# Rescheduling the first chunk of the ternary FFN kernel: weight-sum split between engines, spread-out threshold and quantise steps, and earlier output scales

A Trainium2 kernel in raw Bass, reviewed for correctness before it was run.

## The reference

~~~python
import numpy as np
import jax
import jax.numpy as jnp
def _softmax(x, axis=-1):
    return jax.nn.softmax(x, axis=axis)
def _gelu(x):
    return jax.nn.gelu(x, approximate=True)
def _silu(x):
    return jax.nn.silu(x)
def _sigmoid(x):
    return jax.nn.sigmoid(x)
def _layernorm(x, axis=-1, eps=1e-05):
    m = jnp.mean(x, axis=axis, keepdims=True)
    v = jnp.var(x, axis=axis, keepdims=True)
    return (x - m) / jnp.sqrt(v + eps)
def _scatter_add(tgt, idx, src, axis=0):
    return tgt.at[idx].add(src)
def _segment_sum(src, seg, n):
    return jax.ops.segment_sum(src, seg, n)
kernel_name = 'mk_adaln_ffn_d1_seqx_r4_18b7fc'
def setup_inputs(seed: int=0):
    np.random.seed(seed)
    _w = jnp.asarray
    def _rec_inputs():
        import jax
        import jax.numpy as jnp
        _rk = jax.random.key(seed)
        x = -0.000125 + 0.9999 * jax.random.normal(jax.random.fold_in(_rk, 1), (64, 64, 1024), jnp.float32)
        _lenS = 64 - jax.random.randint(jax.random.fold_in(_rk, 7), (64,), 0, max(1, 64 // 4) + 1, jnp.int32)
        _lenS2 = 64 - jax.random.randint(jax.random.fold_in(_rk, 8), (64,), 0, max(1, 64 // 4) + 1, jnp.int32)
        cond_128 = 0.0061147 + 1.02565 * jax.random.normal(jax.random.fold_in(_rk, 11), (64, 128), jnp.float32)
        return (x, cond_128)
    x, cond_128 = _rec_inputs()
    def _L0_cond_setup():
        import jax, jax.numpy as jnp
        import numpy as np
        K = 8
        T = 1.0
        D_EMBD = 128
        IN_C = 64
        OUT_C = 64
        BS = 32
        H = 1024
        HID = 128
        key = jax.random.key(seed)
        ks = jax.random.split(key, 10)
        s = lambda fan_in: 1.0 / np.sqrt(fan_in)
        return {'x': jax.random.normal(ks[0], (BS, IN_C, H), dtype=jnp.float32), 'embedding': jax.random.normal(ks[1], (BS, D_EMBD), dtype=jnp.float32), 'W0': jax.random.normal(ks[2], (D_EMBD, HID), dtype=jnp.float32) * s(D_EMBD), 'b0': jnp.zeros((HID,), dtype=jnp.float32), 'W1': jax.random.normal(ks[3], (HID, HID), dtype=jnp.float32) * s(HID), 'b1': jnp.zeros((HID,), dtype=jnp.float32), 'W2': jax.random.normal(ks[4], (HID, K), dtype=jnp.float32) * s(HID), 'b2': jnp.zeros((K,), dtype=jnp.float32), 'weight': jax.random.normal(ks[5], (K, OUT_C, IN_C, 1), dtype=jnp.float32) * s(IN_C), 'bias_k': jax.random.normal(ks[6], (K, OUT_C), dtype=jnp.float32) * 0.1}
    _L0_cond_all = _L0_cond_setup()
    _L0_cond_in = {k: v for k, v in _L0_cond_all.items() if k in ('W0', 'b0', 'W1', 'b1', 'W2', 'b2', 'weight', 'bias_k')}
    del _L0_cond_all
    def _L0_ffn_setup():
        import jax, jax.numpy as jnp
        import numpy as np
        EPS = 1e-05
        def _bitlinear(x, w):
            scale = jnp.mean(jnp.abs(w))
            q = jnp.round(jnp.clip(w / (scale + EPS), -1.0, 1.0))
            deq = q * scale
            return x @ deq.T
        key = jax.random.key(seed)
        k1, k2, k3, k4 = jax.random.split(key, 4)
        B, S, H, I = (4, 512, 1024, 2752)
        return {'hidden_states': jax.random.normal(k1, (B, S, H), dtype=jnp.float32), 'w_gate': jax.random.normal(k2, (I, H), dtype=jnp.float32) * 0.02, 'w_up': jax.random.normal(k3, (I, H), dtype=jnp.float32) * 0.02, 'w_down': jax.random.normal(k4, (H, I), dtype=jnp.float32) * 0.02}
    _L0_ffn_all = _L0_ffn_setup()
    _L0_ffn_in = {k: v for k, v in _L0_ffn_all.items() if k in ('w_gate', 'w_up', 'w_down')}
    del _L0_ffn_all
    return {'x': x, 'cond_128': cond_128, 'L0_cond_W0': _L0_cond_in['W0'], 'L0_cond_b0': _L0_cond_in['b0'], 'L0_cond_W1': _L0_cond_in['W1'], 'L0_cond_b1': _L0_cond_in['b1'], 'L0_cond_W2': _L0_cond_in['W2'], 'L0_cond_b2': _L0_cond_in['b2'], 'L0_cond_weight': _L0_cond_in['weight'], 'L0_cond_bias_k': _L0_cond_in['bias_k'], 'L0_ffn_w_gate': _L0_ffn_in['w_gate'], 'L0_ffn_w_up': _L0_ffn_in['w_up'], 'L0_ffn_w_down': _L0_ffn_in['w_down']}
def reference(x, cond_128, L0_cond_W0, L0_cond_b0, L0_cond_W1, L0_cond_b1, L0_cond_W2, L0_cond_b2, L0_cond_weight, L0_cond_bias_k, L0_ffn_w_gate, L0_ffn_w_up, L0_ffn_w_down):
    import jax
    import jax.numpy as jnp
    def _L0_cond_ref(x, embedding, W0, b0, W1, b1, W2, b2, weight, bias_k):
        import jax, jax.numpy as jnp
        import numpy as np
        K = 8
        T = 1.0
        D_EMBD = 128
        IN_C = 64
        OUT_C = 64
        BS = 32
        H = 1024
        HID = 128
        h = jax.nn.gelu(embedding @ W0 + b0, approximate=False)
        h = jax.nn.gelu(h @ W1 + b1, approximate=False)
        att = jax.nn.softmax((h @ W2 + b2) / T, axis=-1)
        agg_w = jnp.einsum('bk,koi->boi', att, weight[..., 0])
        agg_b = att @ bias_k
        out = jnp.einsum('boi,bih->boh', agg_w, x) + agg_b[:, :, None]
        return out
    def _L0_ffn_ref(hidden_states, w_gate, w_up, w_down):
        import jax, jax.numpy as jnp
        import numpy as np
        EPS = 1e-05
        def _bitlinear(x, w):
            scale = jnp.mean(jnp.abs(w))
            q = jnp.round(jnp.clip(w / (scale + EPS), -1.0, 1.0))
            deq = q * scale
            return x @ deq.T
        gate = _bitlinear(hidden_states, w_gate)
        up = _bitlinear(hidden_states, w_up)
        inter = gate * up
        out = _bitlinear(inter, w_down)
        return out
    x = x + _L0_ffn_ref(_L0_cond_ref(x, cond_128, L0_cond_W0, L0_cond_b0, L0_cond_W1, L0_cond_b1, L0_cond_W2, L0_cond_b2, L0_cond_weight, L0_cond_bias_k), L0_ffn_w_gate, L0_ffn_w_up, L0_ffn_w_down)
    return x
_drawn_inputs = setup_inputs
def setup_inputs(seed=0):
    import zlib
    import numpy as np
    out = dict(_drawn_inputs(seed))
    spreads = {'L0_cond_b0': (0.0, 0.8), 'L0_cond_b1': (0.0, 2.0), 'L0_cond_b2': (0.0, 2.0)}
    factors = {'cond_128': 7.162,
     'L0_cond_W0': 6.831,
     'L0_cond_W1': 6.348,
     'L0_cond_W2': 6.016,
     'L0_cond_weight': 2.848,
     'L0_cond_bias_k': 8.0,
     'L0_ffn_w_gate': 2.936,
     'L0_ffn_w_up': 2.809,
     'L0_ffn_w_down': 2.813}
    for name, (base, spread) in spreads.items():
        noise = np.random.default_rng([zlib.crc32(name.encode()), seed]).standard_normal(out[name].shape)
        drawn = base * np.exp(spread * noise) if base else spread * noise
        out[name] = jnp.asarray(drawn.astype(out[name].dtype))
    for name, factor in factors.items():
        out[name] = (out[name] * factor).astype(out[name].dtype)
    return out
~~~

## The kernel before

This version passed the check below.

Parts that the change does not touch are left out, as marked.

~~~python
import concourse.bass as bass
from concourse import mybir
from contextlib import ExitStack
def adaln_ternary_ffn(nc: bass.Bass, x, cond, w0, b0, w1, b1, w2, b2, wk, bias_k, w_gate, w_up, w_down, out):
    f32, bf16, f16, f8, i32 = (mybir.dt.float32, mybir.dt.bfloat16, mybir.dt.float16,
                               mybir.dt.float8e4, mybir.dt.int32)
    ALU, ACT, AX = mybir.AluOpType, mybir.ActivationFunctionType, mybir.AxisListType
    P = 128
    B, C, H = x.shape
    F = w_gate.shape[0]
    NK = wk.shape[0]
    EPS = 1e-5
    TOK = 512
    NT = TOK // P
    NC = B * C // TOK
    BC = TOK // C
    KH = H // P
    FT = F // P
    FR = F - FT * P
    assert FR == 64 and C == 64
    GU = 2 * FT + 1
    UP = FT + 1
    HB = H // TOK
    DN = NT * HB
    OO = P // NK
    OG = C // OO
    CT = 1024
    DP = -(-F // CT)
    L1_LOG = 14
    PROD = 2.0 ** -15
    EXPONENT = 0x7F800000
    NG, ND = FT + 1, KH * DP
    NQ = 2 * NG + ND
    tiles = []
    for w, order in ((w_gate, range(NG)), (w_up, [FT, *range(FT)])):
        for f in order:
            rows = min(P, F - f * P)
            tiles.append((w[f * P:f * P + rows, :], rows, H))
    for r in range(KH):
        for m in range(DP):
            cols = min(CT, F - m * CT)
            tiles.append((w_down[r * P:(r + 1) * P, m * CT:m * CT + cols], P, cols))
    SLOTS = ([("xr", t) for t in range(4)] + [("raw", 0)], [("wd", i) for i in range(5)],
             [("wu", i) for i in range(5)], [("inter", i) for i in range(3, 10)], [("ys", i) for i in range(4)])
    base, wd, wu, it, yy = SLOTS
    loads = []
    loads += [(n, True, True, s) for n, s in enumerate(wd + base + it + wu)]
    loads += [(NG + m, True, False, s) for m, s in zip((19, 20, 21), wd)]
    held = wd[3:] + base + wd[:3] + yy + [("prod", 0)] + it[3:]
    loads += [(NG + m, True, True, s) for m, s in zip([*range(4, 19), *range(4)], held)]
    loads += [(NG + m, False, True, s) for m, s in zip((19, 20, 21), held)]
    HOLD = 9
    loads += [(2 * NG + n, True, False, (base[1:] + wd[:3])[i % 7]) for i, n in enumerate(range(HOLD, ND))]
    last = yy + [base[4], base[3], base[1], base[2], base[0]]
    loads += [(2 * NG + n, True, True, s) for n, s in enumerate(last)]
    loads += [(2 * NG + n, False, True, last[(n - HOLD) % HOLD]) for n in range(HOLD, ND)]
    def hidden(n):
        return n if n < NG else (n - 1) % NG
    summed = [e for e, (n, s, _, _) in enumerate(loads) if s]
    q_load = {n: e for e, (n, _, q, _) in enumerate(loads) if q}
    assert len(summed) == NQ and sorted(q_load) == list(range(NQ))
    SCD = 3
    SUM_DVE = (0, 1, 7, 10, 17, 19, 21)
    on_act = [i not in SUM_DVE if i < NG else i % 4 != 1 if i < 2 * NG else
              i % 3 != 1 if i < 2 * NG + 12 else i % 3 == 1 for i in range(NQ)]
    def sum_count(i):
        return on_act[i], sum(on_act[k] == on_act[i] for k in range(i + 1))
    order0 = [("T", 0)]
    nt, ns = 1, NG
    def extend(what, first, count):
        order0.extend((what, first + i) for i in range(count))
        return first + count
    for f in range(FT):
        order0.append(("G", f))
        if f < 11:
            ns = extend("S", ns, 1 if f == 0 else 3 if f == 9 else 2)
        if f == 10:
            order0.append(("M", 1))
        elif f == 11:
            order0.append(("W", 1))
        nt = extend("T", nt, 1 if f == 10 else 0 if f == 11 else 2)
        if f >= 15:
            ns = extend("S", ns, 2)
    for u in range(UP):
        order0.append(("U", u))
        ns = extend("S", ns, min(4, NQ - ns))
        if u == 2:
            order0.append(("M", 2))
        if u == 3:
            order0.append(("W", 2))
        nt = extend("T", nt, min(1 if u < 4 else 1 + u % 2, (2 * NG if u < 4 else NQ) - nt))
    assert nt == NQ and ns == NQ
    ctx = ExitStack()
    with ctx:
        def sb(name, shape, dt):
            return ctx.enter_context(nc.sbuf_tensor(name, shape, dt))
        def sem(name):
            return ctx.enter_context(nc.semaphore(name))
        wgT = sb("wgT", [P, KH, FT * P], f8)
        wuT = sb("wuT", [P, KH, FT * P], f8)
        wrT = sb("wrT", [P, KH, 2 * FR], f8)
        wdT = sb("wdT", [P, FT + 1, H], f8)
        inter = sb("inter", [P, FT, TOK], f32)
        inter_r = sb("inter_r", [P, TOK], f16)
        yp = sb("yp", [P, KH, 2, TOK], f16)
        ys = sb("ys", [P, KH, TOK], f32)
        xa = sb("xa", [P, NT, H], f32)
        xr = sb("xr", [P, NT, H], f32)
        aT = sb("aT", [P, B // 2, C], f32)
        ablk = sb("ablk", [P, NT, P], f32)
        bprod = sb("bprod", [NK, TOK], f32)
        bbc = sb("bbc", [P, TOK], f32)
        prod = sb("prod", [P, 2, TOK], f32)
        g_r = sb("g_r", [P, TOK], f32)
        hi_r = sb("hi_r", [P, TOK], f16)
        ab = sb("ab", [P, 2, TOK], bf16)
        l1 = sb("l1", [P, TOK], bf16)
        p2 = sb("p2", [P, TOK], f32)
        p2b = l1[0:1, :]
        scl = bbc
        raw5 = sb("raw5", [P, CT], f32)
        NM = 4
        msk = sb("msk", [P, NM, CT], f8)
        gts = [ab[:, :, :].rearrange("p a n -> p (a n)"), bbc[:, :].bitcast(bf16)]
        junk = msk[:, :, :].rearrange("p m n -> p (m n)").bitcast(bf16)
        identb = sb("identb", [P, P], bf16)
        onesb = sb("onesb", [P, P], bf16)
        ones = sb("ones", [P, P], f32)
        attT = sb("attT", [NK, B], f32)
        biask = sb("biask", [NK, C], f32)
        wsum = sb("wsum", [P, ND], f32)
        tot = sb("tot", [P, 3], f32)
        mean = sb("mean", [P, 3], f32)
        thr = sb("thr", [P, 3], f32)
        nthr = sb("nthr", [P, 3], f32)
        kk = sb("kk", [P, 3], f32)
        p2t = sb("p2t", [P, NT], f32)
        osc = sb("osc", [P, NT], f32)
        def slot(which, i):
            if which == "xr":
                return xr[:, i, :]
            if which == "raw":
                return raw5[:, :]
            if which == "prod":
                return prod[:, :, :].rearrange("p a n -> p (a n)")
            if which == "inter":
                return inter[:, 2 * i:2 * i + 2, :].rearrange("p a n -> p (a n)")
            if which == "ys":
                return ys[:, 2 * i:2 * i + 2, :].rearrange("p a n -> p (a n)")
            w = {"wu": wuT, "wd": wdT}[which][:, :, :].rearrange("p a n -> p (a n)")
            return w[:, i * 4 * CT:(i + 1) * 4 * CT].bitcast(f32)
        def raw(e):
            n, _, _, s = loads[e]
            return slot(*s)[0:tiles[n][1], 0:tiles[n][2]]
        def part(f, i):
            return inter[:, f, :].bitcast(f16)[:, i * TOK:(i + 1) * TOK]
        def early(n):
            return inter[:, n, :]
        w0_sb, w1_sb = early(0)[:, 0:P], early(0)[:, P:2 * P]
        w2_sb = early(0)[:, 2 * P:2 * P + NK]
        b0_sb, b1_sb = early(0)[:, 272:273], early(0)[:, 273:274]
        b2_sb = early(0)[0:B, 280:280 + NK]
        lg = early(0)[0:B, 290:290 + NK]
        ex = early(0)[0:B, 300:300 + NK]
# ... lines 165 to 184 left out
        ps = [ctx.enter_context(nc.psum_tensor(f"ps{i}", [P, TOK], f32)) for i in range(8)]
        GUB, DNB, YB = ps[0:4], ps[4:6], ps[6:8]
        psb = [p[:, :].bitcast(bf16) for p in ps]
        ps8 = [p[:, :].bitcast(f8) for p in ps]
        def quantised(n):
            rows, cols = tiles[n][1:]
            src, buf = raw(q_load[n]), msk[0:rows, n % NM, :]
            both = cols // (2 * P) * 2 * P
            parts = [(src[:, 0:both].rearrange("p (i c) -> p i c", i=2),
# ... lines 194 to 253 left out
        s_o = sem("s_o")
        s_kk = sem("s_kk")
        s_turn_pe, s_turn_pool = sem("s_turn_pe"), sem("s_turn_pool")
        s_st = [sem(f"s_st{t}") for t in range(NT)]
# ... lines 258 to 261 left out
        def _(sp):
            small = {
                1: (s_cond, ((cond_sb, cond), (w0_sb, w0), (b0_sb, b0[:, None]))),
                2: (s_cond2, ((w1_sb, w1), (b1_sb, b1[:, None]), (w2_sb, w2),
                              (b2_sb, b2[None, :].broadcast_to([B, NK])))),
                3: (s_cond3, ((biask[:, :], bias_k),
                              (wk_sb[:, :, 0, :], wk.rearrange("k (a g) i z -> (k a) g (i z)", g=OG)),
# ... lines 269 to 278 left out
            for e, (n, _, _, s) in enumerate(loads):
# ... lines 280 to 284 left out
                if s in last_in:
                    n0, _, quant, _ = loads[last_in[s]]
                    if quant:
                        sp.wait_ge(s_q, n0 + 1)
                    else:
                        act, count = sum_count(summed.index(last_in[s]))
                        sp.wait_ge(s_sum_act if act else s_sum_dve, count)
                elif s[0] == "ys":
                    sp.wait_ge(s_yhi, KH)
# ... lines 294 to 312 left out
        def _(pool):
# ... lines 314 to 323 left out
            def next_chunk(c):
                nc.gpsimd.tensor_tensor(
                    bprod[:, :].rearrange("k (b o) -> k b o", o=C),
                    attT[:, bass.ds(c * BC, BC)].unsqueeze(2).broadcast_to([NK, BC, C]),
                    biask[:, :].unsqueeze(1).broadcast_to([NK, BC, C]), ALU.mult).then_inc(s_bprod, 1)
                if isinstance(c, int) and c == 0:
                    return
                for h in range(2):
                    pool.wait_ge(s_bprod if h == 0 else s_ablk, c + 1 if h == 0 else 2 * c + 1)
                    pool.sem_inc(s_turn_pool, 1)
                    block_diagonal(nc.gpsimd, c, h)
# ... lines 335 to 338 left out
            for k in range(SCD, KH):
                nc.gpsimd.tensor_tensor(ys[:, k, :], ys[:, k, :], scl[:, :], ALU.mult).then_inc(s_yscp, 1)
            for n in range(1, NQ, 2):
                m = min(n // NG, 2)
                raw_arrived(pool, q_load[n])
# ... lines 344 to 350 left out
                nc.gpsimd.tensor_scalar(gts[n // 2 % 2][0:rows, 0:cols], raw(q_load[n]),
                                        thr[0:rows, m:m + 1], None, ALU.is_gt).then_inc(s_gt, 1)
            def chunk(c):
                pool.wait_ge(s_y, KH * c + KH)
# ... lines 355 to 361 left out
        def _(pe):
# ... lines 363 to 387 left out
            def agg_b(c):
# ... lines 389 to 391 left out
                mm(YB[1][:, :], ones[0:NK, :], bprod[:, :]).then_inc(s_bb, 1)
            def conv(c, k):
                if k == 0:
                    pe.wait_ge(s_x, 16 * (c + 1))
# ... lines 396 to 411 left out
            def total(m):
                pe.wait_ge(s_tot, m + 1)
                pe.wait_ge(s_sum_act, sum(on_act[:(NG, 2 * NG, NQ)[m]]))
                if m == 0:
                    pe.wait_ge(s_pos, 1)
                else:
                    pe.wait_ge(s_mean, m)
                mm(YB[0][:, 0:1], ones[:, :], tot[:, m:m + 1]).then_inc(s_totm, 1)
            def transpose(n):
# ... lines 421 to 426 left out
                width = both + cols % (2 * P)
                buf = msk[0:rows, n % NM, :].bitcast(bf16)
                for q in range(0, width, P):
                    w = min(P, width - q)
# ... lines 431 to 435 left out
            def group(c, j):
                if j < 4:
                    if isinstance(c, int) and c == 0:
                        pe.wait_ge(s_aggv, 2 * (OG + j + 1))
                    else:
                        pe.wait_ge(s_uv, UP * c)
                elif j - 4 < FT:
                    pe.wait_ge(s_gv, FT * c + j - 3)
                else:
                    pe.wait_ge(s_uv, UP * c + j - 3 - FT)
                waited(c)
                for k in range(KH):
# ... lines 448 to 452 left out
                    elif j == FT:
                        w = wrT[:, k, :]
                    else:
                        w = wuT[:, k, (j - UP) * P:(j - UP + 1) * P]
                    for i in range(2):
                        last = mm(GUB[j % 4][:, :], w, yp[:, k, i, :], start=(k + i == 0), stop=(k == KH - 1 and i == 1))
                last.then_inc(s_gu, 1)
            def down(c, d):
# ... lines 461 to 463 left out
                elif isinstance(c, int) and c == 0:
                    pe.wait_ge(s_te, NQ)
                else:
                    pe.wait_ge(s_o, DN * c)
                cols = slice(n * TOK, (n + 1) * TOK)
                if d == 0:
                    pe.wait_ge(s_ulo, UP * c + 1)
                waited(c)
                mm(DNB[d % 2][:, :], inter_r[:, t * P:(t + 1) * P], wdT[:, FT, cols], start=True, stop=False)
                for f in range(FT):
                    if d == 0:
                        pe.wait_ge(s_ulo, UP * c + f + 2)
                        waited(c)
                    for i in range(2):
# ... lines 478 to 488 left out
            for k in range(KH):
                conv(0, k)
                if k % 2:
                    agg_w(1, k // 2)
            norms(0)
            norms_T(0)
            total(0)
            for what, n in order0:
                if what == "T":
                    transpose(n)
                elif what == "W":
                    total(n)
                elif what == "G":
                    if n == 0:
                        pe.wait_ge(s_te, 1)
                    else:
                        pe.wait_ge(s_te, n + 1)
                    group(0, n)
                elif what == "U":
                    pe.wait_ge(s_te, NG + n + 1)
                    group(0, FT + n)
                    if n == UP - 3:
                        agg_b(1)
            for k in range(KH):
                conv(1, k)
            downs(0, True)
            def chunk(c, more):
                for j in range(GU):
                    group(c, j)
                    if more and j == UP + 9:
                        agg_b(c + 1)
                    if more and j - UP - 11 in range(KH):
                        conv(c + 1, j - UP - 11)
                downs(c, more)
            with pe.Fori(1, NC - 1) as c:
# ... lines 524 to 526 left out
        def _(act):
# ... lines 528 to 534 left out
            def hi_y(c, k):
                if isinstance(c, int) and c == 0 and k >= SCD:
                    act.wait_ge(s_yscp, k - SCD + 1)
                else:
                    act.wait_ge(s_ysc, KH * c + k + 1 - (0 if isinstance(c, int) and c == 0 else KH - SCD))
                nc.scalar.copy(yp[:, k, 0, :], ys[:, k, :]).then_inc(s_yhi, 1)
            def residual(c, t):
                act.wait_ge(s_x, 16 * (c + 1))
                if isinstance(c, int) and c == 0:
                    act.wait_ge(s_q, 1 + max(n for n, e in q_load.items() if loads[e][3] == ("xr", t)))
                else:
                    act.wait_ge(s_st[t], 16 * HB * c)
                nc.scalar.copy(xr[:, t, :], xa[:, t, :]).then_inc(s_xr, 1)
            def raw_sum(i):
                e = summed[i]
                n = loads[e][0]
                rows, col = tiles[n][1], hidden(n) if n < 2 * NG else n - 2 * NG
                if i == NG or i == 2 * NG:
                    act.wait_ge(s_tot, i // NG)
                raw_arrived(act, e)
                a, bufs = sum_count(i)[1], 2 if i < NG else 1
                if a > bufs:
                    act.wait_ge(s_sum_act, a - bufs)
                dst = junk[:, a % 2 * CT:(a % 2 + 1) * CT] if i < NG else g_r[:, :].bitcast(bf16)
                nc.scalar.activation(dst[0:rows, 0:tiles[n][2]], raw(e), ACT.Abs,
                                     accum_out=wsum[0:rows, col:col + 1]).then_inc(s_sum_act, 1)
            act.wait_ge(s_pe, 2)
            nc.scalar.activation(h1, ps[1][:, 0:B], ACT.Gelu, bias=b0_sb).then_inc(s_ca, 1)
            act.wait_ge(s_pe, 3)
            nc.scalar.activation(h2, ps[2][:, 0:B], ACT.Gelu, bias=b1_sb).then_inc(s_ca, 1)
            act.wait_ge(s_cv, 3)
            nc.scalar.activation(ex, lg, ACT.Exp, bias=nmx, accum_out=esum).then_inc(s_ca, 1)
            for n in (2, 3):
                raw_sum(n)
            def copy_T(n):
                act.wait_ge(s_t, n + 1)
                bank = ps8[4 + n % 2]
                pairs = bank[:, 0:KH * P].rearrange("p (q f i) -> p i q f", f=P, i=2)
                def blocks(dst):
                    return dst.rearrange("p (i q) f -> p i q f", i=2)
                if n < 2 * NG:
                    f = hidden(n)
                    if f < FT:
                        dst = (wgT, wuT)[n // NG][:, :, f * P:(f + 1) * P]
                    else:
                        dst = wrT[:, :, (n // NG) * FR:(n // NG + 1) * FR]
                    rows = tiles[n][1]
                    nc.scalar.copy(blocks(dst), pairs[:, :, :, 0:rows], saturate=False).then_inc(s_te, 1)
                    return
                r, m = divmod(n - 2 * NG, DP)
                f0, nf = m * (CT // P), min(CT // P, FT - m * (CT // P))
                last = nc.scalar.copy(blocks(wdT[:, f0:f0 + nf // 2 * 2, r * P:(r + 1) * P]),
                                      pairs[:, :, 0:nf // 2, :], saturate=False)
                if f0 + nf == FT:
                    nc.scalar.copy(wdT[:, FT - 1, r * P:(r + 1) * P], pairs[:, 0, nf // 2, :], saturate=False)
                    for h in range(2):
                        last = nc.scalar.copy(wdT[h * FR:(h + 1) * FR, FT, r * P:(r + 1) * P],
                                              pairs[0:FR, 0, nf // 2 + 1, :], saturate=False)
                last.then_inc(s_te, 1)
            for k, n in enumerate((4, 5, 6, 8, 9, 11, 12, 13)):
                raw_sum(n)
                magnitudes(0, k)
            for n, tiles_y in ((14, ()), (15, ()), (16, (0, 1)), (18, (2, 3, 4)), (20, (5, 6, 7))):
                raw_sum(n)
                for k in tiles_y:
                    hi_y(0, k)
            copy_T(0)
            def gate(c, f):
                act.wait_ge(s_gu, GU * c + f + 1)
                if f == 0 and not (isinstance(c, int) and c == 0):
                    act.wait_ge(s_dn, DN * c)
                if isinstance(c, int) and c == 0:
                    for n, e in q_load.items():
                        if loads[e][3] == ("inter", f // 2):
                            act.wait_ge(s_q, n + 1)
                nc.scalar.copy(inter[:, f, :], GUB[f % 4][:, :]).then_inc(s_gv, 1)
            def up(c, u):
                if u == 0:
                    act.wait_ge(s_gu, GU * c + FT + 1)
                    if isinstance(c, int) and c == 0:
                        before = [n for what, n in order0[:order0.index(("U", 0))] if what == "S"]
                        act.wait_ge(s_sum_act, sum(on_act[:max(before) + 1]))
                    nc.scalar.copy(g_r[C:P, :], GUB[FT % 4][0:C, :]).then_inc(s_gr, 1)
                    act.wait_ge(s_uv, UP * c + 1)
                    nc.scalar.copy(hi_r[C:P, :], prod[C:P, 0, :]).then_inc(s_hir, 1)
                    nc.scalar.copy(inter_r[0:C, :], prod[C:P, 0, :]).then_inc(s_uhi, 1)
                else:
                    act.wait_ge(s_uv, UP * c + u + 1)
                    nc.scalar.copy(part(u - 1, 0), prod[:, u % 2, :]).then_inc(s_uhi, 1)
            for what, n in order0:
                if what == "T" and n:
                    copy_T(n)
                elif what == "G":
                    gate(0, n)
                elif what == "U":
                    up(0, n)
                    if n - 15 in range(NT):
                        residual(0, n - 15)
                elif what == "S" and on_act[n]:
                    raw_sum(n)
            for k in range(KH):
                magnitudes(1, k)
            for k in range(KH):
                hi_y(1, k)
            def chunk(c, more):
                for f in range(FT):
                    gate(c, f)
                    if f - 4 in range(NT):
                        residual(c, f - 4)
                for u in range(UP):
                    up(c, u)
                    if more and u - 12 in range(KH):
# ... lines 647 to 654 left out
        def _(dve):
            V = nc.vector
            def raw_sum(i):
                e = summed[i]
                n = loads[e][0]
                rows, col = tiles[n][1], hidden(n) if n < 2 * NG else n - 2 * NG
                raw_arrived(dve, e)
                V.tensor_reduce(wsum[0:rows, col:col + 1], raw(e), AX.X, ALU.add,
# ... lines 663 to 671 left out
            dve.wait_ge(s_cv, 4)
            V.tensor_scalar(att, ex, rsum, None, ALU.mult).then_inc(s_cv, 1)
            V.tensor_reduce(mask, ident.rearrange("p (k o) -> p o k", o=OO), AX.X, ALU.add).then_inc(s_cv, 1)
            dve.wait_ge(s_cv, 5)
# ... lines 676 to 682 left out
            for h in range(2):
                V.tensor_tensor(attd[:, h, :, :],
                                attrT[:, h * B // 2:(h + 1) * B // 2].unsqueeze(1).broadcast_to([P, OO, B // 2]),
                                mask.unsqueeze(2).broadcast_to([P, OO, B // 2]), ALU.mult).then_inc(s_cv, 1)
            for g in range(OG):
                dve.wait_ge(s_agg, g + 1)
                agg_copy(0, g)
                if g < 2:
                    raw_sum(g)
            dve.wait_ge(s_aggv, 2 * OG)
            for h in range(2):
                block_diagonal(V, 0, h)
            def agg_b(c):
                dve.wait_ge(s_bb, c + 1)
                V.tensor_copy(bbc[:, :], YB[1][:, :]).then_inc(s_bbv, 1)
            def conv(c, k):
                dve.wait_ge(s_y, KH * c + k + 1)
                if k == 0:
# ... lines 701 to 709 left out
            def add_l1(c, k):
                dve.wait_ge(s_abs, KH * c + k + 1)
                if k == 0:
                    if not (isinstance(c, int) and c == 0):
                        dve.wait_ge(s_norm, c)
                    V.tensor_copy(l1[:, :], ab[:, 0, :]).then_inc(s_l1, 1)
                else:
                    dve.wait_ge(s_l1, KH * c + k)
                    V.tensor_tensor(l1[:, :], l1[:, :], ab[:, k % 2, :], ALU.add).then_inc(s_l1, 1)
            def scales(c):
                dve.wait_ge(s_norm, c + 1)
                V.tensor_scalar(p2[:, :], YB[0][:, :], 2.0 ** -60, None, ALU.max).then_inc(s_pos, 1)
                dve.wait_ge(s_pos, c + 1)
                V.tensor_scalar(p2[:, :].bitcast(i32), p2[:, :].bitcast(i32), EXPONENT, None,
                                ALU.bitwise_and).then_inc(s_p2, 1)
                dve.wait_ge(s_p2, c + 1)
                V.tensor_scalar(scl[:, :].bitcast(i32), p2[:, :].bitcast(i32), -1.0,
                                float((2 * 127 + L1_LOG) << 23), ALU.mult, ALU.add).then_inc(s_scl, 1)
                V.tensor_copy(p2b[:, :], p2[0:1, :]).then_inc(s_p2b, 1)
                dve.wait_ge(s_scl, c + 1)
            def scale_y(c, k):
                V.tensor_tensor(ys[:, k, :], ys[:, k, :], scl[:, :], ALU.mult).then_inc(s_ysc, 1)
            def split_y(c, k):
                dve.wait_ge(s_yhi, KH * c + k + 1)
                V.tensor_tensor(yp[:, k, 1, :], ys[:, k, :], yp[:, k, 0, :], ALU.subtract).then_inc(s_ylo, 1)
            def out_scales(c):
                dve.wait_ge(s_p2T, c + 1)
                V.tensor_copy(p2t[:, :], YB[1][:, 0:NT]).then_inc(s_p2v, 1)
            def out_scales2(c):
                dve.wait_ge(s_p2v, c + 1)
                dve.wait_ge(s_kk, 3)
                V.scalar_tensor_tensor(osc[:, :], p2t[:, :], kk[:, 2:3], p2t[:, :],
                                       ALU.mult, ALU.mult).then_inc(s_osc, 1)
            def partition_sums(m, n):
                i = (NG, 2 * NG, NQ)[m]
                dve.wait_ge(s_sum_act, sum(on_act[:i]))
                dve.wait_ge(s_sum_dve, i - sum(on_act[:i]))
                V.tensor_reduce(tot[:, m:m + 1], wsum[:, 0:n], AX.X, ALU.add).then_inc(s_tot, 1)
            def threshold(m):
                dve.wait_ge(s_totm, m + 1)
                V.tensor_scalar(mean[:, m:m + 1], YB[0][:, 0:1], 1.0 / (F * H), None, ALU.mult).then_inc(s_mean, 1)
                dve.wait_ge(s_mean, m + 1)
                V.tensor_scalar(nthr[:, m:m + 1], mean[:, m:m + 1], EPS, -0.5, ALU.add, ALU.mult)
                V.tensor_scalar(thr[:, m:m + 1], mean[:, m:m + 1], EPS, 0.5, ALU.add, ALU.mult).then_inc(s_thr, 1)
                dve.wait_ge(s_thr, m + 1)
            def quantise(n):
                m, e = min(n // NG, 2), q_load[n]
                rows = tiles[n][1]
                if n % 2 == 0:
                    raw_arrived(dve, e)
                    if n >= NM:
                        dve.wait_ge(s_t, n - NM + 1)
                    for src, gt, _ in quantised(n):
                        last = V.tensor_scalar(gt, src, thr[0:rows, m:m + 1], None, ALU.is_gt, saturate=False)
                    last.then_inc(s_gtv, 1)
                    dve.wait_ge(s_gtv, n // 2 + 1)
                else:
                    dve.wait_ge(s_gt, (n + 1) // 2)
                    if n >= NM:
                        dve.wait_ge(s_t, n - NM + 1)
                for src, gt, dst in quantised(n):
                    last = V.scalar_tensor_tensor(dst, src, nthr[0:rows, m:m + 1], gt, ALU.is_lt, ALU.subtract,
                                                  saturate=False)
                last.then_inc(s_q, 1)
            def product(c, u):
                dve.wait_ge(s_gu, GU * c + FT + u + 1)
                if u >= 2:
                    dve.wait_ge(s_uhi, UP * c + u - 1)
                    dve.wait_ge(s_ulo, UP * c + u - 1)
                elif not (isinstance(c, int) and c == 0):
                    dve.wait_ge(s_uhi, UP * c)
                    dve.wait_ge(s_ulo, UP * c)
                bank = GUB[(FT + u) % 4]
                if u == 0:
                    dve.wait_ge(s_gr, c + 1)
                    V.scalar_tensor_tensor(prod[C:P, 0, :], bank[C:P, :], PROD, g_r[C:P, :],
                                           ALU.mult, ALU.mult).then_inc(s_uv, 1)
                else:
                    dve.wait_ge(s_gv, FT * c + u)
                    V.scalar_tensor_tensor(prod[:, u % 2, :], bank[:, :], PROD, inter[:, u - 1, :],
                                           ALU.mult, ALU.mult).then_inc(s_uv, 1)
            def split(c, u):
                if u == 0:
                    dve.wait_ge(s_hir, c + 1)
                    dve.wait_ge(s_uhi, UP * c + 1)
                    if not (isinstance(c, int) and c == 0):
                        dve.wait_ge(s_dn, DN * c)
                    V.tensor_tensor(inter_r[C:P, :], prod[C:P, 0, :], hi_r[C:P, :], ALU.subtract).then_inc(s_ulo, 1)
                else:
                    dve.wait_ge(s_uhi, UP * c + u + 1)
                    V.tensor_tensor(part(u - 1, 1), prod[:, u % 2, :], part(u - 1, 0),
                                    ALU.subtract).then_inc(s_ulo, 1)
            def output(c, d):
                t, n = d // HB, d % HB
                dve.wait_ge(s_dn, DN * c + d + 1)
                if n == 0:
                    dve.wait_ge(s_xr, NT * c + t + 1)
                cols = slice(n * TOK, (n + 1) * TOK)
                V.scalar_tensor_tensor(xr[:, t, cols], DNB[d % 2][:, :], osc[:, t:t + 1], xr[:, t, cols],
                                       ALU.mult, ALU.add).then_inc(s_o, 1)
            agg_b(0)
            for k in range(KH):
                conv(0, k)
                if k in (2, 4, 6, 7):
                    g = (k - 1) // 2
                    dve.wait_ge(s_agg, OG + g + 1)
                    agg_copy(1, g)
                if k in (3, 5):
                    raw_sum(7 if k == 3 else 10)
            scales(0)
            for k in range(SCD):
                scale_y(0, k)
            for n, tiles_y in ((17, (0, 1, 2)), (19, (3,)), (21, ())):
                raw_sum(n)
                for k in tiles_y:
                    split_y(0, k)
            partition_sums(0, NG)
            split_y(0, 4)
            threshold(0)
            quantise(0)
            for k in range(5, KH):
                split_y(0, k)
            out_scales(0)
            for n in range(1, NM):
                quantise(n)
            ends = (NG, 2 * NG, NQ)
            for what, n in order0:
                if what == "T" and n + NM not in range(ends[min(n // NG, 2)], ends[min(n // NG, 2)] + NM):
                    quantise(n + NM)
                if what == "S" and not on_act[n]:
                    raw_sum(n)
                if what == "M":
                    partition_sums(n, (NG, ND)[n - 1])
                    threshold(n)
                    for i in range(NM):
                        quantise(n * NG + i)
                if what == "U":
                    if n == UP - 2:
                        agg_b(1)
                    product(0, n)
                    if n >= 1:
                        split(0, n - 1)
            split(0, UP - 1)
            V.tensor_scalar(kk[:, 0:1], mean[:, 0:1], -(2.0 ** -(2 * L1_LOG)) / PROD, None, ALU.mult).then_inc(s_kk, 1)
            dve.wait_ge(s_kk, 1)
            V.tensor_tensor(kk[:, 1:2], kk[:, 0:1], mean[:, 1:2], ALU.mult).then_inc(s_kk, 1)
            dve.wait_ge(s_kk, 2)
            V.tensor_tensor(kk[:, 2:3], kk[:, 1:2], mean[:, 2:3], ALU.mult).then_inc(s_kk, 1)
            out_scales2(0)
            for k in range(KH):
                conv(1, k)
            def outputs(c, more):
                output(c, 0)
                if more:
                    scales(c + 1)
                    for k in range(KH):
                        scale_y(c + 1, k)
                for d in range(1, DN):
                    output(c, d)
                    if more:
                        split_y(c + 1, d - 1)
                if more:
                    split_y(c + 1, KH - 1)
                    out_scales(c + 1)
                    out_scales2(c + 1)
            outputs(0, True)
            def chunk(c, more):
                for u in range(UP):
                    product(c, u)
                    if u >= 1:
                        split(c, u - 1)
                    if more and u == 11:
                        agg_b(c + 1)
                    if more and u - 12 in range(KH):
                        conv(c + 1, u - 12)
                split(c, UP - 1)
                outputs(c, more)
            with dve.Fori(1, NC - 1) as c:
                chunk(c, True)
            chunk(NC - 1, False)
_INS = ['x', 'cond_128', 'L0_cond_W0', 'L0_cond_b0', 'L0_cond_W1', 'L0_cond_b1', 'L0_cond_W2', 'L0_cond_b2',
        'L0_cond_weight', 'L0_cond_bias_k', 'L0_ffn_w_gate', 'L0_ffn_w_up', 'L0_ffn_w_down']
_OUTS = [((64, 64, 1024), 'float32')]
def kernel(**inputs):
    import numpy as _np
    import concourse.bacc as _bacc
    from concourse import mybir as _mybir
    from concourse.bass_utils import run_bass_kernel_spmd as _run
    nc = _bacc.Bacc("TRN2", target_bir_lowering=False, num_devices=1)
    arrays, args = {}, []
    for name in _INS:
        a = _np.ascontiguousarray(inputs[name])
        arrays[f"in_{name}_dram"] = a
        args.append(nc.dram_tensor(f"in_{name}_dram", a.shape, _mybir.dt.from_np(a.dtype), kind="ExternalInput").ap())
    for i, (shape, dtype) in enumerate(_OUTS):
        dt = _mybir.dt.from_np(_np.dtype(dtype))
        args.append(nc.dram_tensor(f"out_{i}_dram", shape, dt, kind="ExternalOutput").ap())
# ... lines 907 to 910 left out
~~~

## The change

The change shortens stalls on the Vector engine while the weights are loaded, summed, quantised and transposed during chunk 0. Some absolute-value sums move between ScalarE and VectorE. The threshold for the up and down weights is now computed at the `W` step, next to the TensorE total, instead of blocking at the `M` step. The second to fourth quantised tiles of `w_up` and `w_down` become explicit `Q` entries in `order0`, those of `w_down` being spread over two `U` steps. The weight scale product and `out_scales2(0)` move into the middle of the up phase, and `conv(1, 0)` is drained before the last split.

~~~diff
--- before.py
+++ after.py
@@ -59,13 +59,14 @@
     summed = [e for e, (n, s, _, _) in enumerate(loads) if s]
     q_load = {n: e for e, (n, _, q, _) in enumerate(loads) if q}
     assert len(summed) == NQ and sorted(q_load) == list(range(NQ))
     SCD = 3
-    SUM_DVE = (0, 1, 7, 10, 17, 19, 21)
+    SUM_DVE = (0, 1, 7, 10, 17, 21)
     on_act = [i not in SUM_DVE if i < NG else i % 4 != 1 if i < 2 * NG else
-              i % 3 != 1 if i < 2 * NG + 12 else i % 3 == 1 for i in range(NQ)]
+              i % 3 != 1 if i < 2 * NG + 12 else i % 2 == 0 for i in range(NQ)]
     def sum_count(i):
         return on_act[i], sum(on_act[k] == on_act[i] for k in range(i + 1))
+    NM = 4
     order0 = [("T", 0)]
     nt, ns = 1, NG
     def extend(what, first, count):
         order0.extend((what, first + i) for i in range(count))
@@ -77,8 +78,9 @@
         if f == 10:
             order0.append(("M", 1))
         elif f == 11:
             order0.append(("W", 1))
+            extend("Q", NG + 1, NM - 1)
         nt = extend("T", nt, 1 if f == 10 else 0 if f == 11 else 2)
         if f >= 15:
             ns = extend("S", ns, 2)
     for u in range(UP):
@@ -87,8 +89,10 @@
         if u == 2:
             order0.append(("M", 2))
         if u == 3:
             order0.append(("W", 2))
+        if u in (4, 5):
+            extend("Q", 2 * NG + 2 * u - 7, 2 if u == 4 else 1)
         nt = extend("T", nt, min(1 if u < 4 else 1 + u % 2, (2 * NG if u < 4 else NQ) - nt))
     assert nt == NQ and ns == NQ
     ctx = ExitStack()
     with ctx:
@@ -118,9 +122,8 @@
         p2 = sb("p2", [P, TOK], f32)
         p2b = l1[0:1, :]
         scl = bbc
         raw5 = sb("raw5", [P, CT], f32)
-        NM = 4
         msk = sb("msk", [P, NM, CT], f8)
         gts = [ab[:, :, :].rearrange("p a n -> p (a n)"), bbc[:, :].bitcast(bf16)]
         junk = msk[:, :, :].rearrange("p m n -> p (m n)").bitcast(bf16)
         identb = sb("identb", [P, P], bf16)
@@ -593,9 +596,9 @@
                 last.then_inc(s_te, 1)
             for k, n in enumerate((4, 5, 6, 8, 9, 11, 12, 13)):
                 raw_sum(n)
                 magnitudes(0, k)
-            for n, tiles_y in ((14, ()), (15, ()), (16, (0, 1)), (18, (2, 3, 4)), (20, (5, 6, 7))):
+            for n, tiles_y in ((14, ()), (15, ()), (16, (0, 1)), (18, (2, 3)), (19, ()), (20, (4, 5, 6, 7))):
                 raw_sum(n)
                 for k in tiles_y:
                     hi_y(0, k)
             copy_T(0)
@@ -770,8 +773,14 @@
                 for src, gt, dst in quantised(n):
                     last = V.scalar_tensor_tensor(dst, src, nthr[0:rows, m:m + 1], gt, ALU.is_lt, ALU.subtract,
                                                   saturate=False)
                 last.then_inc(s_q, 1)
+            def weight_scales():
+                V.tensor_scalar(kk[:, 0:1], mean[:, 0:1], -(2.0 ** -(2 * L1_LOG)) / PROD, None, ALU.mult).then_inc(s_kk, 1)
+                dve.wait_ge(s_kk, 1)
+                V.tensor_tensor(kk[:, 1:2], kk[:, 0:1], mean[:, 1:2], ALU.mult).then_inc(s_kk, 1)
+                dve.wait_ge(s_kk, 2)
+                V.tensor_tensor(kk[:, 2:3], kk[:, 1:2], mean[:, 2:3], ALU.mult).then_inc(s_kk, 1)
             def product(c, u):
                 dve.wait_ge(s_gu, GU * c + FT + u + 1)
                 if u >= 2:
                     dve.wait_ge(s_uhi, UP * c + u - 1)
@@ -818,12 +827,12 @@
                     raw_sum(7 if k == 3 else 10)
             scales(0)
             for k in range(SCD):
                 scale_y(0, k)
-            for n, tiles_y in ((17, (0, 1, 2)), (19, (3,)), (21, ())):
-                raw_sum(n)
-                for k in tiles_y:
-                    split_y(0, k)
+            raw_sum(17)
+            for k in range(4):
+                split_y(0, k)
+            raw_sum(21)
             partition_sums(0, NG)
             split_y(0, 4)
             threshold(0)
             quantise(0)
@@ -839,25 +848,25 @@
                 if what == "S" and not on_act[n]:
                     raw_sum(n)
                 if what == "M":
                     partition_sums(n, (NG, ND)[n - 1])
+                if what == "W":
                     threshold(n)
-                    for i in range(NM):
-                        quantise(n * NG + i)
+                    quantise(n * NG)
+                if what == "Q":
+                    quantise(n)
                 if what == "U":
                     if n == UP - 2:
                         agg_b(1)
                     product(0, n)
                     if n >= 1:
                         split(0, n - 1)
+                    if n == UP // 2:
+                        weight_scales()
+                        out_scales2(0)
+            conv(1, 0)
             split(0, UP - 1)
-            V.tensor_scalar(kk[:, 0:1], mean[:, 0:1], -(2.0 ** -(2 * L1_LOG)) / PROD, None, ALU.mult).then_inc(s_kk, 1)
-            dve.wait_ge(s_kk, 1)
-            V.tensor_tensor(kk[:, 1:2], kk[:, 0:1], mean[:, 1:2], ALU.mult).then_inc(s_kk, 1)
-            dve.wait_ge(s_kk, 2)
-            V.tensor_tensor(kk[:, 2:3], kk[:, 1:2], mean[:, 2:3], ALU.mult).then_inc(s_kk, 1)
-            out_scales2(0)
-            for k in range(KH):
+            for k in range(1, KH):
                 conv(1, k)
             def outputs(c, more):
                 output(c, 0)
                 if more:
~~~

## The check

The check is the build for the chip, then a run in the instruction-level simulator with its race detector on. The run must end, and the outputs must be finite and agree with the reference within bounds. The ways it can end:

A. it passes
B. a data race: two accesses to the same memory (SBUF, PSUM or DRAM) that nothing orders, a PSUM bank conflict among them
C. a semaphore race: a wait that different increments can meet, or an increment or clear that is not ordered with a wait and can change what the wait sees
D. deadlock or hang: instructions wait on each other for ever, whether the build finds the cycle, the simulator stops, or the run times out
E. NaN or inf turns up in an output or on the way
F. wrong values: finite, but they differ from the reference by more than the check allows
G. a read of memory that was never written or still holds another tile's data, or an access out of bounds
H. the build refuses the kernel: no space, an operand or instruction that the hardware rules do not allow, or a check of the builder such as low-precision accumulation
I. the chip stops the program with an error

## The review, before the run

Constants: NG=22, ND=24, NQ=68, FT=21, UP=22, KH=8, NM=4.

**Sum split.** Gate sums on ScalarE are now 2–6, 8, 9, 11–16, 18, 19, 20. The ACT code issues exactly these 16, in order. VectorE issues 0, 1, 7, 10, 17, 21. For 56..67 the parity rule is applied by both engines through `on_act`. The waits in `partition_sums`, `total` and the SP loop derive from the same list. Safe.

**hi/lo of chunk 0.** `split_y(0, 3)` needs `hi_y(0, 3)`, issued after sum 18. That needs only its first load and one Pool scale. `split_y(0, 4)` needs sums 19 and 20. No cycle.

**`junk` aliasing `msk`.** `quantise(0)` follows `partition_sums(0)`, which waits for all gate sums on ACT. Safe.

**`g_r` as sum scratch.** ACT waits `s_uv` inside `up(0, 0)` before sums 56 and later overwrite it. Safe.

**Up weights.** `order0` gives M1 and T21 at f=10; W1, Q23, Q24, Q25 at f=11; T22, T23 at f=12. VectorE quantises 22, 23, 24, 25, 26, 27, in order. `quantise(25)` waits `s_t` ≥ 22, which T21 gives.

**Scales moved to U11.** `mean[:, 2]` is written at W2 (u=3), `p2t` earlier. `osc` is first read in `output(0, 0)`. Safe.

**`conv(1, 0)` before `split(0, UP - 1)`.** Visible TensorE code reaches `conv(1, 0)` before `downs(0, True)`, so it does not need that last split. The raw tiles held in `ys` have been quantised by then.

**Down weights.** This is the place that deserves the least trust. T entries consume `nt` as 40..43 at u=0..3, then T44 at u=4 and T45, T46 at u=5. The line `extend("Q", 2 * NG + 2 * u - 7, 2 if u == 4 else 1)` gives Q45, Q46 at u=4 and Q47 at u=5. The list reads:

U3, W2, T43, U4, Q45, Q46, **T44**, U5, **Q47**, T45, T46, U6, T47.

On VectorE, T44 calls `quantise(n + NM)`, because 48 is not in `range(68, 72)`. The quantise order is therefore 44, 45, 46, **48, 47**, 49.

`s_q` is a bare count, and consumers read a count of n+1 as "tile n is done". After 46 it is 47; after 48 it is 48; only after 47 is it 49. A wait for 48, meant for tile 47, is met by tile 48.

- SP: tile 47 sits in `last[3]` = ys3. The next load into ys3 is tile 56, guarded by `sp.wait_ge(s_q, n0 + 1)` with n0=47. It passes after `quantise(48)`. The DMA may overwrite ys3 while `quantise(47)` has still to read it, behind `product(0, 5)` and `split(0, 4)`.
- PE: T47 reads `msk` buffer 3. Its wait is not shown but must be the same count, s_q ≥ 48. U6 on PE adds only `s_uv` ≥ 3 and `s_te` ≥ 29, neither of which follows Q47. The buffer write is unordered with the transpose.
- Pool: tile 51 reuses `gts[1]`, which `quantise(47)` reads. A count-based guard there, also not shown, would have the same hole.

The SP hole is fully visible and enough alone. No later wait closes it, since SP proceeds on the count and VectorE does not wait for that load before `quantise(47)`.

**Hang.** `quantise(48)` waits `s_t` ≥ 45, which needs T44, which needs `s_q` ≥ 45. That holds. `s_gtv` reaches 25 at tile 48. `quantise(47)` waits `s_gt` ≥ 24, and Pool can supply it. All counts are eventually reached, so there is no deadlock.

**Semaphore race.** `s_q` is raised by VectorE alone, so its values are deterministic. The unordered accesses are to data.

**Wrong values.** The ternary weights of tile 47 could be corrupted, but the race detector should report the unordered accesses first.

**Build.** Shapes, dtypes and allocations are unchanged; `NM` only moves up. Nothing new to refuse.

Chances: A 4%, B 85%, C 2%, D 3%, E 0.5%, F 4%, G 1%, H 0.4%, I 0.1%.
Forecast: B.

## The result

The version failed with a data race.

~~~text
RaceCondition: Single-core race (core 0)
WRITE(ys) without proper synchronization with prior op READ(ys) which is Pool instruction #43, but this WRITE is only synchronized with Pool instructions through #42. The current op is SDMA packets on HWDGE queue of SP (qSPDynamicHW) engines 0,1,2,3,4,5,6,7,8,9,10,11,12,13,14,15 (#85 on engine 0).
Prior Instruction I-468 :  PL TensorScalarPtr wait:S[s_q]>=44 out=[dt.bfloat16@bbc_set:[[1024, 128], [1, 1024]]] in=[dt.float32@ys_set+3072:[[4096, 128], [1, 1024]], dt.float32@thr_set+2:[[3, 128], [1, 1]]] op0=AluOpType.is_gt reverse0=False op1=AluOpType.bypass reverse1=False apply_transpose=False is_tensor_scalar_addr=False is_scalar_tensor_tensor=False is_tensor_tensor_scan=False negate_second_output=False  update:S[s_gt]++1
Current Instruction I-193 :  SP DMACopy wait:S[s_q]>=48 out=[dt.float32@ys_set+3072:[[4096, 128], [1, 1024]]] in=[dt.float32@in_L0_ffn_w_down_dram_set+1409024:[[2752, 128], [1, 1024]]] queue=qSPDynamicHW mode=Copy oob_is_err=True cce_op=AluOpType.bypass single_packet=False ant_dge_precooked=True  update:S[s_raw_ys3]+=16
~~~

## The repair

A later version passed the same check. Against the failing version:

~~~diff
--- before.py
+++ after.py
@@ -84,20 +84,20 @@
         if f >= 15:
             ns = extend("S", ns, 2)
     for u in range(UP):
         order0.append(("U", u))
         ns = extend("S", ns, min(4, NQ - ns))
         if u == 2:
             order0.append(("M", 2))
         if u == 3:
             order0.append(("W", 2))
-        if u in (4, 5):
-            extend("Q", 2 * NG + 2 * u - 7, 2 if u == 4 else 1)
+        if u == 4:
+            extend("Q", 2 * NG + 1, NM - 1)
         nt = extend("T", nt, min(1 if u < 4 else 1 + u % 2, (2 * NG if u < 4 else NQ) - nt))
     assert nt == NQ and ns == NQ
     ctx = ExitStack()
     with ctx:
         def sb(name, shape, dt):
             return ctx.enter_context(nc.sbuf_tensor(name, shape, dt))
         def sem(name):
             return ctx.enter_context(nc.semaphore(name))
         wgT = sb("wgT", [P, KH, FT * P], f8)
~~~

## Why

**The fault.** `order0` entries tell VectorE in what order to quantise tiles. The change adds, for the down weights, `extend("Q", 2 * NG + 2 * u - 7, 2 if u == 4 else 1)`. With NG=22 this gives Q45 and Q46 at u=4 and Q47 at u=5.

The T entries run on their own counter. `nt` is 40 when the U steps begin, so u=0..3 place T40..T43, u=4 places T44, and u=5 places T45 and T46. Within one u the Q entries come before the T entries, so the list reads: W2, T43, U4, Q45, Q46, T44, U5, Q47, T45, T46.

On VectorE, W2 runs `quantise(44)`. T43 runs nothing, because 47 lies in `range(44, 48)`. T44 runs `quantise(48)`, because 48 does not lie in `range(68, 72)`. The order is therefore 44, 45, 46, 48, 47, 49.

**Why the order matters.** Each quantise ends with `last.then_inc(s_q, 1)`. A count carries no tile number, yet SP reads it as one: `sp.wait_ge(s_q, n0 + 1)`. After tile 46 the count is 47. Tile 48 brings it to 48, and only tile 47 brings it to 49.

**The tool's message.** The current DMA reads `w_down` at 1409024 = 512 × 2752. That is row block r=4, m=0, which is tile 44 + 4·3 = 56. It writes `ys_set+3072`, slot ys3, because `last[(12 - 9) % 9]` is `last[3]`. The previous tenant of ys3 is tile 47, hence the wait `S[s_q]>=48`.

The prior instruction is Pool's `is_gt`. It reads the same slot with `thr` column 2 and writes `bbc`, that is `gts[1]`. Tile 47 has n // 2 % 2 = 1 and reads ys3, so this is its compare.

VectorE's `quantise(47)` would have ordered that read, through `dve.wait_ge(s_gt, (n + 1) // 2)`, a wait for 24. When tile 48 raises `s_q` to 48, `quantise(47)` has not run. Tile 48 is even and makes its own compare on VectorE, so the last `s_gt` wait passed is 23, from tile 45. This fits "only synchronized with Pool instructions through #42", if Pool's compares have consecutive numbers.

**The repair.** `if u == 4:` with `extend("Q", 2 * NG + 1, NM - 1)` puts Q45, Q46 and Q47 before T44. The order becomes 44, 45, 46, 47, 48, and `s_q` ≥ 48 again means that tile 47 is done. That covers VectorE's own read and, through `s_gt` ≥ 24, Pool's read. The SP wait is unchanged but its meaning is restored, so this is a cure and not a silencing. No other executable line differs.

The rest of the change stayed in the version that passed and is not at fault: the sum split, `threshold` at W, the Q group at f=11, `weight_scales` at `UP // 2`, and `conv(1, 0)` before the split. The Q group at f=11 was safe because Q23..Q25 all precede T22, which triggers `quantise(26)`.

**Not settled.** The message names one race, so other holes of the same count are not shown by the run. VectorE's read of ys3 in `quantise(47)` lacks order in the same way. The compare of tile 47 waits `S[s_q]>=44`, so by the same pattern tile 51 would wait for 48 before overwriting `gts[1]`, which `quantise(47)` reads. The wait of TensorE's `transpose(47)` stands in left-out lines.

## On a chip

It could do harm. By the Trainium skill's architecture page, engines are ordered only by semaphores, and by the code the load of tile 56 into ys3 may start before VectorE, still behind `product(0, 5)` and `split(0, 4)`, reads tile 47 there; part of `w_down` would then be quantised from the wrong rows, with no error. Whether the load would land early enough in practice is not run.

## The review in hindsight

The forecast was right. The deciding step was writing out the merged list and then VectorE's own order, "44, 45, 46, **48, 47**, 49", and asking what a bare count of 48 means to SP. That named the slot ys3, the tiles 47 and 56, and the very wait the tool printed.

One real flaw is small. The review described the SP hole only through VectorE's read in `quantise(47)`, and listed Pool only for reuse of `gts[1]`. The code shows Pool reading the same raw slot, `raw(q_load[n])`, for every odd tile. Pool's read is ordered before SP's load only through the `s_gt` wait in `quantise(47)`. That is the read the detector named.

## What to carry to other kernels

When one counting semaphore stands for "item n is done", the items must finish in index order; after a change of schedule, write out the producer's actual order and check it at every boundary between separately generated groups. Here two numberings, Q's computed from `u` and T's from the counter `nt`, fed the same producer and crossed at one place only. For each wait on the count, list every engine that reads the freed buffer, including those ordered only through another engine's wait.
